# A change to a kernel

A Trainium2 kernel in raw Bass. Each change is traced through the code before it is run; then its result is given, and at the end why.

## The kernel

This version passes the check below. Parts that the changes do not touch are left out, as marked.

~~~python
from contextlib import ExitStack
import concourse.bass as bass
from concourse import mybir
F32 = mybir.dt.float32
BF16 = mybir.dt.bfloat16
I32 = mybir.dt.int32
ALU = mybir.AluOpType
ACT = mybir.ActivationFunctionType
AX_X = mybir.AxisListType.X
# ... lines 10 to 23 stand in the diff
def after(eng, sem, count):
    if isinstance(count, int) and count <= 0:
        return
    eng.wait_ge(sem, count)
def ticks(eng, total, unroll, lag, emit):
    whole = total // unroll
    for t in range(unroll):
        emit(0, t)
    with eng.Fori(1, whole) as i:
        for u in range(unroll):
            emit(i, u)
    for t in range(whole * unroll, total + lag):
        emit(t // unroll, t % unroll)
def live(i, u, unroll, lag, total):
    return not isinstance(i, int) or 0 <= unroll * i + u - lag < total
def build(nc, x, src, dst, w0, b0, w1, att_src, att_dst, bias, out):
# ... lines 40 to 45 stand in the diff
    NP = NC * P
    G = E // GE + NB
    G = cdiv(G, U) * U
# ... lines 49 to 56 stand in the diff
    def step_rows(t, s):
        return t[bass.ds(s * (STEP * P), STEP * P), :].rearrange("(q p) f -> p q f", p=P)
    with ExitStack() as ctx:
        def sb(name, shape, dt=F32, to=ctx):
            return to.enter_context(nc.sbuf_tensor(name, shape, dt))
        def psum(name, shape, dt=F32, to=ctx):
            return to.enter_context(nc.psum_tensor(name, shape, dt))
        def sem(name):
            return ctx.enter_context(nc.semaphore(name))
        def sems(name, n):
            return [sem(f"{name}{k}") for k in range(n)]
        iota_row = sb("iota_row", [P, P])
        iota_bf = sb("iota_bf", [P, P], BF16)
        iota_part = sb("iota_part", [P, 1])
        trash = sb("trash", [P, 1])
        ident = sb("ident", [P, P])
        before = sb("before", [P, P])
        upto = sb("upto", [P, P])
        ones = sb("ones", [P, P])
# ... lines 76 to 80 left out
        node3 = sb("node3", [P, NC, 3])
        s_load = sems("s_load_", 2)
        s_iota = sem("s_iota")
        s_const = sem("s_const")
        s_cast = sem("s_cast")
        s_edges_out = sem("s_edges_out")
        s_zero = sem("s_zero")
        s_zero_out = sem("s_zero_out")
        s_bits = sem("s_bits")
        s_split = sem("s_split")
# ... lines 91 to 105 stand in the diff
            zeros = sb("zeros", [P, 25 * D], F32, ph)
            ps_hist = psum("ps_hist", [P, NB], F32, ph)
            with nc.Block() as block:
                @block.sync
# ... lines 110 to 121 stand in the diff
                    rows = NP + P
                    chunk = 25 * P
                    n = 0
                    for k in range(COPIES):
                        for r in range(0, rows, chunk):
                            m = min(chunk, rows - r)
# ... lines 128 to 138 left out
                def _(dve):
                    dve.wait_ge(s_iota, 3)
                    nc.vector.tensor_copy(iota_row[:, :], int_row[:, :]).then_inc(s_const, 1)
                    nc.vector.tensor_copy(iota_bf[:, :], int_row[:, :]).then_inc(s_const, 1)
                    nc.vector.tensor_copy(iota_part[:, :], int_part[:, :]).then_inc(s_const, 1)
                    nc.vector.tensor_copy(block_base[:, :], int_base[:, :]).then_inc(s_const, 1)
                    nc.vector.memset(ones[:, :], 1.0).then_inc(s_const, 1)
# ... lines 146 to 176 stand in the diff
                def _(pe):
                    def count(i, u):
                        b = HB * i + u
# ... lines 180 to 186 stand in the diff
                        last.then_inc(s_counted, 1)
                    for t in range(HB):
                        count(0, t)
                    with pe.Fori(1, BATCHES // HB - 1) as i:
                        for u in range(HB):
# ... lines 192 to 212 left out
        GW = 512
        GPARTS = cdiv(G, GW)
        edge_tab = sb("edge_tab", [P, 4 * G])
# ... lines 216 to 218 left out
        with ExitStack() as ph:
# ... lines 220 to 235 left out
            with nc.Block() as block:
# ... lines 237 to 240 left out
                def _(sp):
# ... lines 242 to 244 left out
                    def load(i, u):
# ... lines 246 to 254 left out
                        else:
                            sp.dma_start(xs[:, u, :, :], step_rows(x, s)).then_inc(s_x[u], 16)
                    ticks(sp, STEPS, 2, 0, load)
                @block.tensor
                def _(pe):
                    pe.matmul(ps_cnt[0:NB, 0:1], hist[:, 0:NB], ones[:, 0:1], start=True, stop=True).then_inc(s_cnt, 1)
# ... lines 261 to 270 left out
                    def step(i, u):
                        s = 2 * i + u
                        if live(i, u, 2, 0, STEPS):
                            last = isinstance(i, int) and s == STEPS - 1
                            pe.wait_ge(s_x[u], 16 * (i + 1) + (16 if last and TAIL // P else 0))
# ... lines 276 to 291 left out
                def _(act):
                    act.wait_ge(s_deg, 1)
                    nc.scalar.activation(root[:, :], dis[:, :], ACT.Sqrt).then_inc(s_sqrt, 1)
                    def copy(i, u):
                        s = 2 * i + u
                        act.wait_ge(s_xt, s + 1)
                        after(act, s_xw, s - 1)
                        nc.scalar.copy(xT[:, u, :], ps_xt[u][:, :]).then_inc(s_xtc, 1)
                    ticks(act, STEPS, 2, 0, copy)
                @block.vector
                def _(dve):
                    nc.vector.tensor_scalar(dis[:, :], hist[:, :], 1.0, None, ALU.add).then_inc(s_deg, 1)
                    dve.wait_ge(s_cnt, 1)
# ... lines 305 to 321 stand in the diff
                    nc.vector.tensor_scalar(past[0:NB, :], gf[0:NB, :], ng[0:NB, 3:4], None,
                                            ALU.is_ge).then_inc(s_past, 1)
                    nc.vector.tensor_scalar(edge_base[0:1, :], gf[0:1, :], float(GE), None,
                                            ALU.mult).then_inc(s_past, 1)
                    dve.wait_ge(s_past, 2)
                    for c in range(GPARTS):
                        w = min(GW, G - c * GW)
                        at = slice(c * GW, c * GW + w)
                        dve.wait_ge(s_tab, 2 * c + 1)
                        nc.vector.tensor_copy(group_block[0:1, at], ps_tab[0:1, 0:w]).then_inc(s_tabc, 1)
                        dve.wait_ge(s_tab, 2 * c + 2)
                        nc.vector.tensor_tensor(edge_base[0:1, at], edge_base[0:1, at], ps_tab[0:1, 0:w],
                                                ALU.add).then_inc(s_tabc, 1)
# ... lines 335 to 341 left out
                    def scale(i, u):
                        s = 2 * i + u
                        dve.wait_ge(s_xw, s + 1)
                        nc.vector.tensor_tensor(xb[:, u, :, :], ps_xw[u][:, :, :],
                                                b0_bc[:, None, :].broadcast_to([P, STEP, D]), ALU.add).then_inc(s_xb, 1)
                        dve.wait_ge(s_xb, s + 1)
                        nc.vector.tensor_tensor(
                            y[:, bass.ds(s * (STEP * P), STEP * P)].rearrange("p (q f) -> p q f", f=D), xb[:, u, :, :],
                            dis[:, bass.ds(s * STEP, STEP)].unsqueeze(2).broadcast_to([P, STEP, D]),
                            ALU.mult).then_inc(s_y, 1)
# ... lines 352 to 357 left out
                    for t in range(LAST // 2 * 2 - 2, LAST - 1):
                        scale(t // 2, t % 2)
                    dve.wait_ge(s_xt, LAST - 1)
                    nc.vector.memset(xs[:, LAST % 2, :, :], 0.0).then_inc(s_xpad, 1)
                    for t in range(LAST - 1, STEPS):
                        scale(t // 2, t % 2)
        s_row = sems("s_row_", U)
# ... lines 365 to 371 stand in the diff
        s_mixc = sem("s_mixc")
        s_msg = sem("s_msg")
        s_msgc = sem("s_msgc")
        s_saved = sem("s_saved")
        s_scat = sems("s_scat_", COPIES)
        H = U // 2
# ... lines 378 to 393 stand in the diff
            with nc.Block() as block:
                @block.sync
                def _(sp):
                    def load(i, u):
# ... lines 398 to 421 stand in the diff
                            pe.wait_ge(s_oh, 2 * CHUNKS * t)
                            after(pe, s_mixc, t - 2)
                            for j in range(CHUNKS):
                                m = pe.matmul(ps_mix[v][:, j * P:(j + 1) * P], oh[:, v, j, :], same[:, v, j, :],
                                              start=True, stop=True)
                            m.then_inc(s_mix, 1)
                        if live(i, u, U, 2, G):
# ... lines 429 to 431 left out
                            after(pe, s_msgc, t - 3)
                            for j in range(CHUNKS):
                                m = pe.matmul(ps_msg[v][:, j, :], mix[:, v, j * P:(j + 1) * P],
                                              y[:, bass.ds(b * P, P)], start=True, stop=True)
                            m.then_inc(s_msg, 1)
# ... lines 437 to 473 stand in the diff
                    def tick(i, u):
                        t = U * i + u
                        if live(i, u, U, 0, G):
# ... lines 477 to 498 stand in the diff
                            k = (CHUNKS * u + j) % COPIES
                            after(pool, s_scat[k], 16 * at_pair(i, u))
                            pool.nop(nofuse=True)
                            pool.indirect_dma_start(sums[k], bass.IndirectOffsetOnAxis(idx[:, v, j:j + 1], 0),
                                                    msg[:, v, j, :], None, compute_op=ALU.add).then_inc(s_scat[k], 16)
                    ticks(pool, G, U, 0, tick)
                    for k in range(COPIES):
                        pool.wait_ge(s_scat[k], 16 * (G * CHUNKS // COPIES))
# ... lines 507 to 511 left out
        s_wcat = sem("s_wcat")
# ... lines 513 to 523 left out
        s_node = sem("s_node")
# ... lines 525 to 527 left out
        with ExitStack() as ph:
# ... lines 529 to 531 left out
            wcat = sb("wcat", [P, D + 2], F32, ph)
# ... lines 533 to 542 left out
            hxs = sb("hxs", [P, 2, STEP, HX], F32, ph)
            ps_t = [psum(f"ps_t{k}", [P, STEP * P], F32, ph) for k in range(2)]
            ps_h = [psum(f"ps_h{k}", [P, 2, 512], F32, ph) for k in range(2)]
            with nc.Block() as block:
# ... lines 547 to 571 left out
                def _(act):
                    act.wait_ge(s_wt, 1)
                    nc.scalar.copy(w1t[:, :], ps_t[0][:, 0:D]).then_inc(s_wtc, 1)
                    def step(i, u):
                        s = 2 * i + u
                        if live(i, u, 2, 0, STEPS):
                            act.wait_ge(s_ag, STEP * (s + 1))
                            nc.scalar.activation(rt[:, u, :], mv[:, u, :, 1], ACT.Sqrt, bias=eps[:, 0:1]).then_inc(s_rt, 1)
                        if live(i, u, 2, 1, STEPS):
# ... lines 581 to 583 left out
                            nc.scalar.copy(x1T[:, v, :], ps_t[v][:, :]).then_inc(s_x1tc, 1)
                            act.wait_ge(s_h, s)
                            if not isinstance(i, int) or s - 1 >= 2:
                                act.wait_ge(s_out1[v], 32 * (i if u else i - 1) if not isinstance(i, int)
                                            else 32 * ((s - 1) // 2))
                                after(act, s_hx1, s - 2)
                            nc.scalar.copy(hxs[:, v, :, :].rearrange("p (a q) f -> p a (q f)", a=2),
                                           ps_h[v][:, :, 0:2 * HX]).then_inc(s_hxc, 1)
                            act.wait_ge(s_hx1, s)
                            act.dma_start(step_rows(hx, s - 1), hxs[:, v, :, :]).then_inc(s_out1[v], 16)
                            act.dma_start(step_rows(x1_dram, s - 1), x1[:, v, :, :]).then_inc(s_out1[v], 16)
                    ticks(act, STEPS, 2, 1, step)
                    act.wait_ge(s_out1[0], 32 * cdiv(STEPS, 2))
                    act.wait_ge(s_out1[1], 32 * (STEPS // 2))
                @block.tensor
                def _(pe):
                    pe.wait_ge(s_wl[0], 16)
                    pe.transpose(ps_t[0][:, 0:D], w1_sb[:, :], ident[:, :]).then_inc(s_wt, 1)
# ... lines 602 to 604 left out
                    pe.matmul(ps_h[0][:, 0, 0:2], w1t[:, :], att[:, :], start=True, stop=True).then_inc(s_wa, 1)
                    pe.wait_ge(s_wcat, 2)
                    def step(i, u):
# ... lines 608 to 614 left out
                        if live(i, u, 2, 1, STEPS):
# ... lines 616 to 619 left out
                            for q in range(STEP):
                                m = pe.matmul(ps_h[v][:, q // 2, q % 2 * HX:q % 2 * HX + HX],
                                              x1T[:, v, q * P:(q + 1) * P], wcat[:, :], start=True, stop=True)
                            m.then_inc(s_h, 1)
                    ticks(pe, STEPS, 2, 1, step)
                @block.vector
                def _(dve):
                    nc.vector.memset(eps[:, :], EPS)
# ... lines 628 to 638 stand in the diff
                        nc.vector.tensor_copy(
                            acc[:, bass.ds(s * (STEP * (P + 1)), STEP * (P + 1))].rearrange("p (q f) -> p q f", f=P + 1),
                            hxs[:, v, :, 0:D + 1]).then_inc(s_node, 1)
                    def step(i, u):
                        s = 2 * i + u
                        if live(i, u, 2, 0, STEPS):
# ... lines 645 to 649 left out
                            nc.vector.tensor_tensor(r0, cs[:, u, 0, :], cs[:, u, 1, :], ALU.add).then_inc(s_sum, 1)
                            nc.vector.tensor_tensor(r1, cs[:, u, 2, :], cs[:, u, 3, :], ALU.add).then_inc(s_sum, 1)
                            dve.wait_ge(s_sum, 3 * s + 2)
                            nc.vector.tensor_tensor(r0, r0, r1, ALU.add).then_inc(s_sum, 1)
                            dve.wait_ge(s_sum, 3 * s + 3)
                            nc.vector.tensor_tensor(r1, r0, y[:, bass.ds(s * (STEP * P), STEP * P)],
                                                    ALU.add).then_inc(s_res, 1)
                            dve.wait_ge(s_res, 3 * s + 1)
                            nc.vector.tensor_tensor(r0q, r1q, dis[:, bass.ds(s * STEP, STEP)].unsqueeze(2).broadcast_to(
                                [P, STEP, D]), ALU.mult).then_inc(s_res, 1)
                            dve.wait_ge(s_res, 3 * s + 2)
                            nc.vector.tensor_tensor(r1, r0, xs[:, u, :], ALU.add).then_inc(s_res, 1)
# ... lines 662 to 675 left out
                            for q in range(STEP):
                                nc.vector.tensor_scalar(x1[:, u, q, :], r1q[:, q, :], mv[:, u, q, 0:1], ri[:, u, q:q + 1],
                                                        ALU.subtract, ALU.mult).then_inc(s_x1n, 1)
# ... lines 679 to 682 left out
                    with dve.Fori(1, (STEPS - 1) // 2) as i:
                        for u in range(2):
                            step(i, u)
                    nc.vector.memset(xs[:, (STEPS - 1) % 2, :], 0.0).then_inc(s_pad0, 1)
# ... lines 687 to 712 stand in the diff
        s_acc = sem("s_acc")
# ... lines 714 to 728 stand in the diff
                @block.gpsimd
                def _(pool):
                    def tick(i, u):
                        t = U * i + u
# ... lines 733 to 741 left out
                def _(act):
                    def tick(i, u):
                        t = U * i + u
                        if live(i, u, U, 0, G):
                            v = u % 2
                            act.wait_ge(s_mask, CHUNKS * (t + 1))
# ... lines 748 to 770 stand in the diff
                def _(pe):
                    def tick(i, u):
# ... lines 773 to 803 stand in the diff
                            for j in range(CHUNKS):
# ... lines 805 to 851 stand in the diff
                    ticks(dve, G, U, LA, tick)
        s_bias = sem("s_bias")
        s_rd = sem("s_rd")
        s_xin = sems("s_xin_", 2)
# ... lines 856 to 862 left out
        with ExitStack() as ph:
# ... lines 864 to 873 left out
            with nc.Block() as block:
                @block.sync
                def _(sp):
                    sp.dma_start(bias_bc[:, :], bias.rearrange("(o f) -> o f", o=1).broadcast_to([P, D])
                                 ).then_inc(s_bias, 16)
                    def load(i, u):
                        s = 2 * i + u
                        after(sp, s_o, 3 * (s - 1))
                        sp.dma_start(xs[:, u, :, :], step_rows(x1_dram, s)).then_inc(s_xin[u], 16)
                    ticks(sp, STEPS, 2, 0, load)
                @block.scalar
                def _(act):
                    def root(i, u):
                        s = 2 * i + u
                        act.wait_ge(s_oa, STEP * (s + 1))
                        nc.scalar.activation(rt[:, u, :], mv[:, u, :, 1], ACT.Sqrt, bias=eps[:, 0:1]).then_inc(s_ort, 1)
# ... lines 890 to 900 left out
                    act.wait_ge(s_store[1], 16 * (STEPS // 2))
# ... lines 902 to 956 left out
~~~

## The check

Each version is built for the chip and then run in the instruction-level simulator with its race detector on. The run must end, and the outputs must be finite and agree with the reference within bounds. A version can fail by a data race, a semaphore race, a deadlock, NaN or inf, wrong values, a read of memory that it has not written, or a refusal by the build. The simulator fills memory that was never written with NaN and refuses most reads of bytes that still belong to an earlier tile.

## Change 1, to the kernel above

~~~diff
--- before.py
+++ after.py
@@ -10,14 +10,15 @@
 P = 128
 CHUNKS = 2
 GE = CHUNKS * P
-U = 6
+U = 8
 COPIES = 4
 STEP = 4
-MASKED = -1e36
+MASKED = 1e36
 SLOPE = 0.2
 EPS = 1e-5
-HT = 5
-HB = 5
+TINY = 2.0 ** -12
+HT = 4
+HB = 4
 HX = P + 2
 def cdiv(a, b):
     return -(-a // b)
@@ -40,6 +41,7 @@
     N, D = x.shape
     E = src.shape[0]
     ET = E // P
+    ETP = cdiv(ET, HT * HB) * HT * HB
     NB = cdiv(N, P)
     STEPS = cdiv(NB + 1, STEP)
     NC = STEPS * STEP
@@ -49,8 +51,7 @@
     EP = E + GE
     TAIL = N - (STEPS - 1) * STEP * P
     assert D == P and E % P == 0 and NB < P and 0 < TAIL < STEP * P
-    assert (ET // HT) % HB == 0 and ET % HT == 0
-    edges = nc.dram_tensor("edges", (EP, 2), F32, kind="Internal").ap()
+    edges = nc.dram_tensor("edges", (2, EP, 2), BF16, kind="Internal").ap()
     sums = [nc.dram_tensor(f"sums{k}", (NP + P, D), F32, kind="Internal").ap() for k in range(COPIES)]
     hx = nc.dram_tensor("hx", (NP, HX), F32, kind="Internal").ap()
     x1_dram = nc.dram_tensor("x1_dram", (NP, D), F32, kind="Internal").ap()
@@ -91,15 +92,17 @@
         s_onehot = sem("s_onehot")
         s_counted = sem("s_counted")
         s_hist = sem("s_hist")
-        BATCHES = ET // HT
+        BATCHES = ETP // HT
         with ExitStack() as ph:
             src_i = sb("src_i", [P, ET], I32, ph)
             dst_i = sb("dst_i", [P, ET], I32, ph)
-            bits = sb("bits", [P, 2, ET], I32, ph)
-            lohi = sb("lohi", [P, 2, ET], F32, ph)
-            pairs = sb("pairs", [P, ET, 2], F32, ph)
-            pad_pairs = sb("pad_pairs", [1, GE, 2], F32, ph)
-            onehots = sb("onehots", [P, HB, HT, P + NB], BF16, ph)
+            bits = sb("bits", [P, 3, ET], I32, ph)
+            lohi = sb("lohi", [P, 2, ETP], BF16, ph)
+            parts = sb("parts", [P, 2, ET, 2], BF16, ph)
+            pad_parts = sb("pad_parts", [1, 2, GE, 2], BF16, ph)
+            iota_rep = sb("iota_rep", [P, P, HT], BF16, ph)
+            onehots = sb("onehots", [P, HB, P + NB, HT], BF16, ph)
+            earlier = sb("earlier", [P, P], F32, ph)
             int_row = sb("int_row", [P, P], I32, ph)
             int_part = sb("int_part", [P, 1], I32, ph)
             int_base = sb("int_base", [P, NC], I32, ph)
@@ -110,12 +113,13 @@
                 def _(sp):
                     sp.dma_start(dst_i[:, :], dst.rearrange("(p t) -> p t", p=P)).then_inc(s_load[0], 16)
                     sp.dma_start(src_i[:, :], src.rearrange("(p t) -> p t", p=P)).then_inc(s_load[1], 16)
-                    sp.wait_ge(s_cast, 4)
-                    sp.dma_start(edges[0:E, :].rearrange("(p t) c -> p (t c)", p=P),
-                                 pairs[:, :, :].rearrange("p t c -> p (t c)")).then_inc(s_edges_out, 16)
-                    sp.dma_start(edges[E:EP, :].rearrange("(o t) c -> o (t c)", o=1),
-                                 pad_pairs[:, :, :].rearrange("p t c -> p (t c)")).then_inc(s_edges_out, 16)
-                    sp.wait_ge(s_edges_out, 32)
+                    sp.wait_ge(s_cast, 8)
+                    for k in range(2):
+                        sp.dma_start(edges[k, 0:E, :].rearrange("(p t) c -> p (t c)", p=P),
+                                     parts[:, k, :, :].rearrange("p t c -> p (t c)")).then_inc(s_edges_out, 16)
+                        sp.dma_start(edges[k, E:EP, :].rearrange("(o t) c -> o (t c)", o=1),
+                                     pad_parts[:, k, :, :].rearrange("p t c -> p (t c)")).then_inc(s_edges_out, 16)
+                    sp.wait_ge(s_edges_out, 64)
                 @block.scalar
                 def _(act):
                     act.wait_ge(s_zero, 1)
@@ -146,31 +150,46 @@
                     nc.vector.memset(hist[:, :], 0.0).then_inc(s_const, 1)
                     dve.wait_ge(s_const, 6)
                     nc.vector.tensor_scalar(trash[:, :], iota_part[:, :], float(NP), None, ALU.add).then_inc(s_const, 1)
-                    for tile, op in ((ident, ALU.is_equal), (before, ALU.is_lt), (upto, ALU.is_ge)):
+                    for tile, op in ((ident, ALU.is_equal), (earlier, ALU.is_lt), (upto, ALU.is_ge)):
                         nc.vector.tensor_scalar(tile[:, :], iota_row[:, :], iota_part[:, 0:1], None, op).then_inc(s_const, 1)
+                    dve.wait_ge(s_const, 10)
+                    nc.vector.tensor_scalar(before[:, :], earlier[:, :], TINY, 1.0, ALU.mult, ALU.add).then_inc(s_const, 1)
+                    nc.vector.tensor_copy(iota_rep[:, :, :], iota_row[:, :].unsqueeze(2).broadcast_to([P, P, HT])
+                                          ).then_inc(s_const, 1)
                     dve.wait_ge(s_load[0], 16)
                     nc.vector.tensor_scalar(bits[:, 0, :], dst_i[:, :], P - 1, None, ALU.bitwise_and).then_inc(s_bits, 1)
                     nc.vector.tensor_scalar(bits[:, 1, :], dst_i[:, :], P.bit_length() - 1, None,
                                             ALU.arith_shift_right).then_inc(s_bits, 1)
+                    nc.vector.memset(lohi[:, :, ET:ETP], float(P)).then_inc(s_split, 1)
                     dve.wait_ge(s_bits, 2)
-                    nc.vector.tensor_copy(lohi[:, :, :], bits[:, :, :]).then_inc(s_split, 1)
-                    nc.vector.tensor_copy(pairs[:, :, 1], dst_i[:, :]).then_inc(s_cast, 1)
-                    dve.wait_ge(s_load[1], 16)
-                    nc.vector.tensor_copy(pairs[:, :, 0], src_i[:, :]).then_inc(s_cast, 1)
-                    nc.vector.memset(pad_pairs[:, :, 0], float(N)).then_inc(s_cast, 1)
-                    nc.vector.memset(pad_pairs[:, :, 1], float(2 * NP)).then_inc(s_cast, 1)
-                    dve.wait_ge(s_split, 1)
+                    nc.vector.tensor_copy(lohi[:, :, 0:ET], bits[:, 0:2, :]).then_inc(s_split, 1)
+                    dve.wait_ge(s_const, 12)
+                    dve.wait_ge(s_split, 2)
                     def onehot(i, u):
                         b = HB * i + u
                         after(dve, s_counted, b - HB + 1)
-                        for j in range(HT):
-                            t = b * HT + j
-                            nc.vector.tensor_scalar(onehots[:, u, j, 0:P], iota_bf[:, :], lohi[:, 0, bass.ds(t, 1)],
-                                                    None, ALU.is_equal)
-                            last = nc.vector.tensor_scalar(onehots[:, u, j, P:P + NB], iota_bf[:, 0:NB],
-                                                           lohi[:, 1, bass.ds(t, 1)], None, ALU.is_equal)
+                        for k, at, n in ((0, 0, P), (1, P, NB)):
+                            last = nc.vector.tensor_tensor(
+                                onehots[:, u, at:at + n, :], iota_rep[:, 0:n, :],
+                                lohi[:, k, None, bass.ds(b * HT, HT)].broadcast_to([P, n, HT]), ALU.is_equal)
                         last.then_inc(s_onehot, 1)
                     ticks(dve, BATCHES, HB, 0, onehot)
+                    high = ~(P - 1)
+                    dve.wait_ge(s_load[1], 16)
+                    nc.vector.tensor_scalar(bits[:, 1, :], dst_i[:, :], high, None, ALU.bitwise_and).then_inc(s_bits, 1)
+                    nc.vector.tensor_scalar(bits[:, 2, :], src_i[:, :], high, None, ALU.bitwise_and).then_inc(s_bits, 1)
+                    dve.wait_ge(s_bits, 4)
+                    nc.vector.tensor_copy(parts[:, 0, :, 1], bits[:, 1, :]).then_inc(s_cast, 1)
+                    nc.vector.tensor_copy(parts[:, 1, :, 1], bits[:, 0, :]).then_inc(s_cast, 1)
+                    nc.vector.tensor_copy(parts[:, 0, :, 0], bits[:, 2, :]).then_inc(s_cast, 1)
+                    dve.wait_ge(s_cast, 3)
+                    nc.vector.tensor_scalar(bits[:, 0, :], src_i[:, :], P - 1, None, ALU.bitwise_and).then_inc(s_bits, 1)
+                    dve.wait_ge(s_bits, 5)
+                    nc.vector.tensor_copy(parts[:, 1, :, 0], bits[:, 0, :]).then_inc(s_cast, 1)
+                    nc.vector.memset(pad_parts[:, 0, :, 0], float(N // P * P)).then_inc(s_cast, 1)
+                    nc.vector.memset(pad_parts[:, 1, :, 0], float(N % P)).then_inc(s_cast, 1)
+                    nc.vector.memset(pad_parts[:, 0, :, 1], float(2 * NP)).then_inc(s_cast, 1)
+                    nc.vector.memset(pad_parts[:, 1, :, 1], 0.0).then_inc(s_cast, 1)
                     dve.wait_ge(s_counted, BATCHES)
                     nc.vector.tensor_copy(hist[:, 0:NB], ps_hist[:, :]).then_inc(s_hist, 1)
                 @block.tensor
@@ -180,7 +199,7 @@
                         pe.wait_ge(s_onehot, b + 1)
                         for j in range(HT):
                             last = nc.tensor.matmul(
-                                ps_hist[:, :], onehots[:, u, j, 0:P], onehots[:, u, j, P:P + NB],
+                                ps_hist[:, :], onehots[:, u, 0:P, j], onehots[:, u, P:P + NB, j],
                                 start=isinstance(i, int) and i == 0 and u == 0 and j == 0,
                                 stop=isinstance(i, int) and b == BATCHES - 1 and j == HT - 1,
                                 skip_group_check=True)
@@ -305,17 +324,17 @@
                     nc.vector.tensor_copy(ng[0:NB, 0:1], ps_cnt[0:NB, 0:1]).then_inc(s_ng, 1)
                     nc.vector.tensor_scalar(ng_i[0:NB, 0:1], ps_cnt[0:NB, 0:1], float(GE - 1), None,
                                             ALU.add).then_inc(s_bits, 1)
-                    dve.wait_ge(s_bits, 3)
+                    dve.wait_ge(s_bits, 6)
                     nc.vector.tensor_scalar(ng_i[0:NB, 1:2], ng_i[0:NB, 0:1], GE.bit_length() - 1, None,
                                             ALU.arith_shift_right).then_inc(s_bits, 1)
-                    dve.wait_ge(s_bits, 4)
+                    dve.wait_ge(s_bits, 7)
                     nc.vector.tensor_copy(ng[0:NB, 1:2], ng_i[0:NB, 1:2]).then_inc(s_ng, 1)
                     dve.wait_ge(s_ng, 2)
                     nc.vector.scalar_tensor_tensor(out=ng[0:NB, 2:3], in0=ng[0:NB, 1:2], scalar=-float(GE),
                                                    in1=ng[0:NB, 0:1], op0=ALU.mult, op1=ALU.add).then_inc(s_ng, 1)
                     dve.wait_ge(s_giota, 1)
                     nc.vector.tensor_copy(gf[:, :], gi[:, :]).then_inc(s_split, 1)
-                    dve.wait_ge(s_split, 2)
+                    dve.wait_ge(s_split, 3)
                     dve.wait_ge(s_incl, 1)
                     nc.vector.tensor_copy(ng[0:NB, 3:4], ps_cnt[0:NB, 1:2]).then_inc(s_ng, 1)
                     dve.wait_ge(s_ng, 4)
@@ -365,7 +384,8 @@
         s_bc = sem("s_bc")
         s_cols = sem("s_cols")
         s_oh = sem("s_oh")
-        s_dup = sem("s_dup")
+        s_ones = sem("s_ones")
+        s_whole = sem("s_whole")
         s_tg = sem("s_tg")
         s_idx = sem("s_idx")
         s_mix = sem("s_mix")
@@ -378,16 +398,17 @@
         def at_pair(i, u, lag=0):
             return H * i + (u - lag) // 2
         with ExitStack() as ph:
-            rows = sb("rows", [1, U, GE, 2], F32, ph)
-            cols = sb("cols", [P, 2, 2 * CHUNKS], F32, ph)
+            rows = sb("rows", [2, U, GE, 2], BF16, ph)
+            ones_bf = sb("ones_bf", [2, P], BF16, ph)
+            cols = sb("cols", [P, 4, 2 * CHUNKS], F32, ph)
             oh = sb("oh", [P, 2, CHUNKS, P], BF16, ph)
             same = sb("same", [P, 2, CHUNKS, P], BF16, ph)
-            junk = sb("junk", [P, 2, CHUNKS, P], BF16, ph)
             dup = sb("dup", [P, 2, CHUNKS], F32, ph)
+            dup_i = sb("dup_i", [P, 2, CHUNKS], I32, ph)
             tg = sb("tg", [P, 2, CHUNKS], F32, ph)
-            idx = sb("idx", [P, 2, CHUNKS], I32, ph)
+            idx = sb("idx", [P, 4, CHUNKS], I32, ph)
             mix = sb("mix", [P, 2, CHUNKS * P], F32, ph)
-            msg = sb("msg", [P, 2, CHUNKS, D], F32, ph)
+            msg = sb("msg", [P, 4, CHUNKS, D], F32, ph)
             ps_bc = [psum(f"ps_bc{k}", [P, 512], F32, ph) for k in range(2)]
             ps_mix = [psum(f"ps_mix{k}", [P, CHUNKS * P], F32, ph) for k in range(2)]
             ps_msg = [psum(f"ps_msg{k}", [P, CHUNKS, D], F32, ph) for k in range(2)]
@@ -398,24 +419,25 @@
                         g = U * i + u
                         first = sp.value_load(group_edge[0:1, bass.ds(g, 1)], min_val=0, max_val=E)
                         after(sp, s_bc, g - U + 1)
-                        sp.dma_start(rows[0:1, u, :, :].rearrange("o e c -> o (e c)"),
-                                     edges[bass.ds(first, GE), :].rearrange("(o e) c -> o (e c)", o=1)
+                        sp.dma_start(rows[:, u, :, :].rearrange("o e c -> o (e c)"),
+                                     edges[:, bass.ds(first, GE), :].rearrange("o e c -> o (e c)")
                                      ).then_inc(s_row[u], 16)
                     ticks(sp, G, U, 0, load)
                 @block.tensor
                 def _(pe):
+                    pe.wait_ge(s_ones, 1)
                     def tick(i, u):
                         t = U * i + u
                         if live(i, u, U, 0, G):
                             pe.wait_ge(s_row[u], 16 * (i + 1))
-                            after(pe, s_tg, t - 1)
+                            after(pe, s_oh, 2 * CHUNKS * (t - 1))
                             ps = ps_bc[u % 2]
                             for c in range(2):
                                 for j in range(CHUNKS):
                                     k = GE + CHUNKS * c + j
-                                    pe.matmul(ps[:, k:k + 1], rows[0:1, u, j * P:(j + 1) * P, c], ones[0:1, 0:1],
+                                    pe.matmul(ps[:, k:k + 1], rows[:, u, j * P:(j + 1) * P, c], ones_bf[:, 0:1],
                                               start=True, stop=True)
-                            pe.matmul(ps[:, 0:GE], ones[0:1, :], rows[0:1, u, :, 0], start=True,
+                            pe.matmul(ps[:, 0:GE], ones_bf[:, :], rows[:, u, :, 0], start=True,
                                       stop=True).then_inc(s_bc, 1)
                         if live(i, u, U, 1, G):
                             v = (u - 1) % 2
@@ -437,37 +459,37 @@
                     ticks(pe, G, U, 2, tick)
                 @block.vector
                 def _(dve):
+                    nc.vector.memset(ones_bf[:, :], 1.0).then_inc(s_ones, 1)
                     def tick(i, u):
                         t = U * i + u
-                        v = u % 2
+                        v, v4 = u % 2, u % 4
                         ps = ps_bc[v]
                         b = dve.value_load(group_block[0:1, bass.ds(t, 1)], min_val=0, max_val=NB)
+                        after(dve, s_saved, t - 3)
                         dve.wait_ge(s_bc, t + 1)
-                        after(dve, s_saved, t - 1)
-                        nc.vector.tensor_copy(cols[:, v, 0:CHUNKS], ps[:, GE:GE + CHUNKS]).then_inc(s_cols, 1)
-                        nc.vector.tensor_scalar(cols[:, v, CHUNKS:2 * CHUNKS], ps[:, GE + CHUNKS:GE + 2 * CHUNKS],
+                        nc.vector.tensor_copy(cols[:, v4, 0:CHUNKS], ps[:, GE:GE + CHUNKS]).then_inc(s_cols, 1)
+                        nc.vector.tensor_scalar(cols[:, v4, CHUNKS:2 * CHUNKS], ps[:, GE + CHUNKS:GE + 2 * CHUNKS],
                                                 block_base[:, bass.ds(b, 1)], None, ALU.subtract).then_inc(s_cols, 1)
+                        after(dve, s_mix, t - 1)
                         dve.wait_ge(s_cols, 2 * (t + 1))
-                        after(dve, s_mix, t - 1)
-                        for j in range(CHUNKS):
-                            nc.vector.tensor_scalar(same[:, v, j, :], ps[:, j * P:(j + 1) * P], cols[:, v, j:j + 1],
-                                                    None, ALU.is_equal).then_inc(s_oh, 1)
-                            nc.vector.tensor_scalar(oh[:, v, j, :], iota_bf[:, :],
-                                                    cols[:, v, CHUNKS + j:CHUNKS + j + 1], None,
-                                                    ALU.is_equal).then_inc(s_oh, 1)
                         for j in range(CHUNKS):
                             nc.vector.scalar_tensor_tensor(
-                                out=junk[:, v, j, :], in0=ps[:, j * P:(j + 1) * P], scalar=cols[:, v, j:j + 1],
+                                out=same[:, v, j, :], in0=ps[:, j * P:(j + 1) * P], scalar=cols[:, v4, j:j + 1],
                                 in1=before[:, :], op0=ALU.is_equal, op1=ALU.mult,
-                                accum_out=dup[:, v, j:j + 1]).then_inc(s_dup, 1)
-                        dve.wait_ge(s_dup, CHUNKS * (t + 1))
-                        nc.vector.tensor_scalar(tg[:, v, :], dup[:, v, :], 0.0, trash[:, 0:1], ALU.is_gt,
-                                                ALU.mult).then_inc(s_tg, 1)
+                                accum_out=dup[:, v, j:j + 1]).then_inc(s_oh, 1)
+                            nc.vector.tensor_scalar(oh[:, v, j, :], iota_bf[:, :],
+                                                    cols[:, v4, CHUNKS + j:CHUNKS + j + 1], None,
+                                                    ALU.is_equal).then_inc(s_oh, 1)
+                        dve.wait_ge(s_oh, 2 * CHUNKS * (t + 1))
+                        nc.vector.tensor_copy(dup_i[:, v, :], dup[:, v, :]).then_inc(s_whole, 1)
+                        dve.wait_ge(s_whole, t + 1)
+                        nc.vector.tensor_tensor(tg[:, v, :], dup[:, v, :], dup_i[:, v, :], ALU.not_equal).then_inc(s_tg, 1)
+                        for j in range(CHUNKS):
+                            after(dve, s_scat[(CHUNKS * u + j) % COPIES], 16 * (at_pair(i, u) - 1))
                         dve.wait_ge(s_tg, t + 1)
-                        for j in range(CHUNKS):
-                            after(dve, s_scat[(CHUNKS * u + j) % COPIES], 16 * at_pair(i, u))
-                        nc.vector.tensor_tensor(idx[:, v, :], tg[:, v, :], cols[:, v, 0:CHUNKS],
-                                                ALU.max).then_inc(s_idx, 1)
+                        nc.vector.scalar_tensor_tensor(out=idx[:, v4, :], in0=tg[:, v, :], scalar=trash[:, 0:1],
+                                                       in1=cols[:, v4, 0:CHUNKS], op0=ALU.mult,
+                                                       op1=ALU.max).then_inc(s_idx, 1)
                     ticks(dve, G, U, 0, tick)
                 @block.scalar
                 def _(act):
@@ -477,22 +499,22 @@
                             v = u % 2
                             act.wait_ge(s_cols, 2 * (t + 1))
                             act.nop(nofuse=True)
-                            nc.scalar.copy(edge_tab[:, bass.ds(4 * t, 4)], cols[:, v, :]).then_inc(s_saved, 1)
+                            nc.scalar.copy(edge_tab[:, bass.ds(4 * t, 4)], cols[:, u % 4, :]).then_inc(s_saved, 1)
                             act.wait_ge(s_mix, t + 1)
                             after(act, s_msg, t - 1)
                             nc.scalar.copy(mix[:, v, :], ps_mix[v][:, :]).then_inc(s_mixc, 1)
                         if live(i, u, U, 1, G):
                             v = (u - 1) % 2
+                            for j in range(CHUNKS):
+                                after(act, s_scat[(CHUNKS * (u - 1) + j) % COPIES], 16 * (at_pair(i, u, 1) - 1))
                             act.wait_ge(s_msg, t)
-                            for j in range(CHUNKS):
-                                after(act, s_scat[(CHUNKS * (u - 1) + j) % COPIES], 16 * at_pair(i, u, 1))
-                            nc.scalar.copy(msg[:, v, :, :], ps_msg[v][:, :, :]).then_inc(s_msgc, 1)
+                            nc.scalar.copy(msg[:, (u - 1) % 4, :, :], ps_msg[v][:, :, :]).then_inc(s_msgc, 1)
                     ticks(act, G, U, 1, tick)
                 @block.gpsimd
                 def _(pool):
                     def tick(i, u):
                         t = U * i + u
-                        v = u % 2
+                        v = u % 4
                         pool.wait_ge(s_idx, t + 1)
                         pool.wait_ge(s_msgc, t + 1)
                         for j in range(CHUNKS):
@@ -628,11 +650,11 @@
                     dve.wait_ge(s_wl[0], 16)
                     nc.vector.tensor_copy(wcat[:, 0:D], w1_sb[:, :]).then_inc(s_wcat, 1)
                     dve.wait_ge(s_wa, 1)
-                    nc.vector.tensor_copy(wcat[:, D:D + 2], ps_h[0][:, 0, 0:2]).then_inc(s_wcat, 1)
+                    nc.vector.tensor_scalar(wcat[:, D:D + 2], ps_h[0][:, 0, 0:2], -1.0, None, ALU.mult).then_inc(s_wcat, 1)
                     def nodes(v, s):
                         dve.wait_ge(s_hxc, s + 1)
                         nc.vector.tensor_copy(node3[:, bass.ds(s * STEP, STEP), 0], hxs[:, v, :, D]).then_inc(s_node, 1)
-                        nc.vector.tensor_copy(node3[:, bass.ds(s * STEP, STEP), 2], hxs[:, v, :, D + 1]).then_inc(s_node, 1)
+                        nc.vector.tensor_copy(node3[:, bass.ds(s * STEP, STEP), 1], hxs[:, v, :, D + 1]).then_inc(s_node, 1)
                         dve.wait_ge(s_node, 3 * s + 2)
                         nc.vector.memset(hxs[:, v, :, D], 1.0).then_inc(s_hx1, 1)
                         dve.wait_ge(s_hx1, s + 1)
@@ -687,26 +709,22 @@
                     for t in range((STEPS - 1) // 2 * 2, STEPS + 1):
                         step(t // 2, t % 2)
                     dve.wait_ge(s_node, 3 * STEPS)
-                    nc.vector.tensor_tensor(node3[:, :, 2], node3[:, :, 0], node3[:, :, 2], ALU.add).then_inc(s_node, 1)
-                    nc.vector.tensor_scalar(node3[:, :, 1], node3[:, :, 0], SLOPE, None, ALU.mult).then_inc(s_node, 1)
+                    nc.vector.tensor_tensor(node3[:, :, 1], node3[:, :, 0], node3[:, :, 1], ALU.add).then_inc(s_node, 1)
+                    dve.wait_ge(s_node, 3 * STEPS + 1)
+                    nc.vector.scalar_tensor_tensor(out=node3[:, :, 2], in0=node3[:, :, 1], scalar=SLOPE,
+                                                   in1=node3[:, :, 1], op0=ALU.mult, op1=ALU.min).then_inc(s_node, 1)
                     dve.wait_ge(s_node, 3 * STEPS + 2)
-                    nc.vector.scalar_tensor_tensor(out=node3[:, :, 2], in0=node3[:, :, 2], scalar=SLOPE,
-                                                   in1=node3[:, :, 2], op0=ALU.mult, op1=ALU.max).then_inc(s_node, 1)
-                    dve.wait_ge(s_node, 3 * STEPS + 3)
         yctx.close()
         s_ix = sem("s_ix")
         s_gath = [sems(f"s_gath{u}_", CHUNKS) for u in range(U)]
         s_mask = sem("s_mask")
         s_sc = sem("s_sc")
         s_sct = sem("s_sct")
-        s_mx = sem("s_mx")
         s_z = sem("s_z")
-        s_lk = sem("s_lk")
-        s_mn = sem("s_mn")
+        s_leaky = sem("s_leaky")
+        s_low = sem("s_low")
         s_shift = sem("s_shift")
-        s_mup = sem("s_mup")
         s_exp = sem("s_exp")
-        s_wt2 = sem("s_wt2")
         s_we = sem("s_we")
         s_wec = sem("s_wec")
         s_agg = sem("s_agg")
@@ -714,15 +732,16 @@
         with ExitStack() as ph:
             gidx = sb("gidx", [P, U, CHUNKS], I32, ph)
             rows = sb("grows", [P, U, CHUNKS, HX], F32, ph)
-            mask = sb("mask", [P, 3, CHUNKS, P], F32, ph)
+            mask = sb("mask", [P, 4, CHUNKS, P], BF16, ph)
             sc = sb("sc", [P, 2, CHUNKS, P], F32, ph)
-            mx = sb("mx", [P, 2, 4], F32, ph)
-            shift = sb("shift", [P, 2, 3], F32, ph)
-            ex = sb("ex", [P, 2, 2, CHUNKS * P], F32, ph)
-            fade = sb("fade", [P, 3], F32, ph)
+            z = sb("z", [P, 2, CHUNKS * P], F32, ph)
+            lz = sb("lz", [P, 2, CHUNKS * P], F32, ph)
+            low = sb("low", [P, 2, 1], F32, ph)
+            shift = sb("shift", [P, 2, 2], F32, ph)
             wt = sb("wt", [P, 2, CHUNKS * P], F32, ph)
+            fade = sb("fade", [P, 4], F32, ph)
             we = sb("we", [P, 2, CHUNKS * P], F32, ph)
-            ps_s = [psum(f"ps_s{k}", [P, CHUNKS * P], F32, ph) for k in range(2)]
+            ps_s = [psum(f"ps_s{k}", [P, CHUNKS * P], F32, ph) for k in range(4)]
             ps_w = [psum(f"ps_w{k}", [P, CHUNKS * P], F32, ph) for k in range(2)]
             ps_a = [psum(f"ps_a{k}", [P, P + 1], F32, ph) for k in range(2)]
             with nc.Block() as block:
@@ -748,23 +767,21 @@
                             after(act, s_sct, t - 1)
                             for j in range(CHUNKS):
                                 act.wait_ge(s_gath[u][j], 16 * (i + 1))
-                                nc.scalar.activation(sc[:, v, j, :], mask[:, u % 3, j, :], ACT.Identity,
+                                nc.scalar.activation(sc[:, v, j, :], mask[:, u % 4, j, :], ACT.Identity,
                                                      bias=rows[:, u, j, D + 1:D + 2]).then_inc(s_sc, 1)
                         if live(i, u, U, 1, G):
                             v = (u - 1) % 2
-                            act.wait_ge(s_shift, t)
-                            after(act, s_wt2, t - 2)
-                            after(act, s_acc, t - 3)
-                            nc.scalar.activation(ex[:, v, 0, :], ps_s[v][:, :], ACT.Exp,
-                                                 bias=shift[:, v, 0:1]).then_inc(s_exp, 1)
-                            nc.scalar.activation(ex[:, v, 1, :], ps_s[v][:, :], ACT.Exp, bias=shift[:, v, 1:2],
-                                                 scale=SLOPE).then_inc(s_exp, 1)
-                            w = (u - 1) % 3
-                            nc.scalar.activation(fade[:, w:w + 1], shift[:, v, 2:3], ACT.Exp).then_inc(s_exp, 1)
+                            after(act, s_we, t - 2)
+                            after(act, s_acc, t - 4)
+                            act.wait_ge(s_shift, 2 * t)
+                            nc.scalar.activation(wt[:, v, :], lz[:, v, :], ACT.Exp, bias=shift[:, v, 0:1],
+                                                 scale=-1.0).then_inc(s_exp, 1)
+                            w = (u - 1) % 4
+                            nc.scalar.activation(fade[:, w:w + 1], shift[:, v, 1:2], ACT.Exp).then_inc(s_exp, 1)
                         if live(i, u, U, 2, G):
                             v = u % 2
+                            after(act, s_agg, t - 3)
                             act.wait_ge(s_we, t - 1)
-                            after(act, s_agg, t - 3)
                             nc.scalar.copy(we[:, v, :], ps_w[v][:, :]).then_inc(s_wec, 1)
                     ticks(act, G, U, 2, tick)
                 @block.tensor
@@ -773,31 +790,31 @@
                         t = U * i + u
                         if live(i, u, U, 0, G):
                             v = u % 2
+                            after(pe, s_z, t - 3)
                             pe.wait_ge(s_sc, CHUNKS * (t + 1))
-                            after(pe, s_exp, 3 * (t - 1))
                             for j in range(CHUNKS):
-                                m = pe.transpose(ps_s[v][:, j * P:(j + 1) * P], sc[:, v, j, :], ident[:, :])
+                                m = pe.transpose(ps_s[u % 4][:, j * P:(j + 1) * P], sc[:, v, j, :], ident[:, :])
                             m.then_inc(s_sct, 1)
-                        if live(i, u, U, 1, G):
-                            v = (u - 1) % 2
-                            pe.wait_ge(s_wt2, t)
-                            after(pe, s_wec, t - 2)
+                        if live(i, u, U, 2, G):
+                            v = u % 2
+                            after(pe, s_wec, t - 3)
+                            pe.wait_ge(s_exp, 2 * (t - 1) - 1)
                             for j in range(CHUNKS):
                                 m = pe.transpose(ps_w[v][:, j * P:(j + 1) * P], wt[:, v, j * P:(j + 1) * P],
                                                  ident[:, :])
                             m.then_inc(s_we, 1)
-                        if live(i, u, U, 2, G):
-                            v, w = u % 2, (u - 2) % U
-                            pe.wait_ge(s_wec, t - 1)
-                            after(pe, s_acc, t - 3)
+                        if live(i, u, U, 3, G):
+                            v, w = (u - 3) % 2, (u - 3) % U
+                            after(pe, s_acc, t - 4)
+                            pe.wait_ge(s_wec, t - 2)
                             for j in range(CHUNKS):
                                 m = pe.matmul(ps_a[v][:, :], we[:, v, j * P:(j + 1) * P], rows[:, w, j, 0:P + 1],
                                               start=(j == 0), stop=(j == CHUNKS - 1))
                             m.then_inc(s_agg, 1)
-                    ticks(pe, G, U, 2, tick)
+                    ticks(pe, G, U, 3, tick)
                 @block.vector
                 def _(dve):
-                    LM, LP, LA = 3, 4, 5
+                    LM, LA = 3, 6
                     def tick(i, u):
                         t = U * i + u
                         if live(i, u, U, 0, G):
@@ -805,47 +822,41 @@
                                 after(dve, s_gath[u][j], 16 * i)
                             dve.nop(nofuse=True)
                             nc.vector.tensor_copy(gidx[:, u, :], edge_tab[:, bass.ds(4 * t, CHUNKS)]).then_inc(s_ix, 1)
-                            after(dve, s_sc, CHUNKS * (t - 2))
+                            after(dve, s_sc, CHUNKS * (t - 3))
                             for j in range(CHUNKS):
-                                nc.vector.tensor_scalar(mask[:, u % 3, j, :], iota_row[:, :],
+                                nc.vector.tensor_scalar(mask[:, u % 4, j, :], iota_bf[:, :],
                                                         edge_tab[:, bass.ds(4 * t + CHUNKS + j, 1)], MASKED,
                                                         ALU.not_equal, ALU.mult).then_inc(s_mask, 1)
                         if live(i, u, U, LM, G):
                             g = t - LM
-                            v = (u - LM) % 2
+                            v, w = (u - LM) % 2, (u - LM) % 4
                             b = dve.value_load(group_block[0:1, bass.ds(g, 1)], min_val=0, max_val=NB)
                             dve.wait_ge(s_sct, g + 1)
-                            nc.vector.tensor_reduce(mx[:, v, 0:1], ps_s[v][:, :], AX_X, ALU.max).then_inc(s_mx, 1)
-                            dve.wait_ge(s_mx, g + 1)
-                            nc.vector.tensor_tensor(mx[:, v, 1:2], mx[:, v, 0:1], node3[:, bass.ds(b, 1), 0],
-                                                    ALU.add).then_inc(s_z, 1)
+                            nc.vector.tensor_scalar(z[:, v, :], ps_s[w][:, :], node3[:, bass.ds(b, 1), 0],
+                                                    node3[:, bass.ds(b, 1), 1], ALU.add, ALU.min,
+                                                    accum_out=low[:, v, :]).then_inc(s_z, 1)
+                            after(dve, s_exp, 2 * (g - 1))
                             dve.wait_ge(s_z, g + 1)
-                            nc.vector.scalar_tensor_tensor(out=mx[:, v, 2:3], in0=mx[:, v, 1:2], scalar=SLOPE,
-                                                           in1=mx[:, v, 1:2], op0=ALU.mult, op1=ALU.max
-                                                           ).then_inc(s_lk, 1)
-                            dve.wait_ge(s_lk, g + 1)
-                            after(dve, s_mup, g)
-                            nc.vector.tensor_tensor(mx[:, v, 3:4], mx[:, v, 2:3], node3[:, bass.ds(b, 1), 2],
-                                                    ALU.max).then_inc(s_mn, 1)
-                            dve.wait_ge(s_mn, g + 1)
-                            after(dve, s_exp, 3 * (g - 1))
-                            nc.vector.tensor_scalar(shift[:, v, :], node3[:, bass.ds(b, 1), :].rearrange("p o c -> p (o c)"),
-                                                    mx[:, v, 3:4], None, ALU.subtract).then_inc(s_shift, 1)
-                            dve.wait_ge(s_shift, g + 1)
+                            nc.vector.scalar_tensor_tensor(out=shift[:, v, 0:1], in0=low[:, v, :], scalar=SLOPE,
+                                                           in1=low[:, v, :], op0=ALU.mult, op1=ALU.min
+                                                           ).then_inc(s_shift, 1)
+                            nc.vector.scalar_tensor_tensor(out=lz[:, v, :], in0=z[:, v, :], scalar=SLOPE,
+                                                           in1=z[:, v, :], op0=ALU.mult, op1=ALU.min
+                                                           ).then_inc(s_leaky, 1)
+                            nc.vector.tensor_copy(node3[:, bass.ds(b, 1), 1], low[:, v, :]).then_inc(s_low, 1)
+                            dve.wait_ge(s_leaky, g + 1)
+                            nc.vector.tensor_tensor(shift[:, v, 1:2], shift[:, v, 0:1], node3[:, bass.ds(b, 1), 2],
+                                                    ALU.subtract).then_inc(s_shift, 1)
+                            dve.wait_ge(s_shift, 2 * (g + 1))
                             dve.nop(nofuse=True)
-                            nc.vector.tensor_copy(node3[:, bass.ds(b, 1), 2], mx[:, v, 3:4]).then_inc(s_mup, 1)
-                        if live(i, u, U, LP, G):
-                            g = t - LP
-                            v = (u - LP) % 2
-                            dve.wait_ge(s_exp, 3 * (g + 1))
-                            after(dve, s_we, g - 1)
-                            nc.vector.tensor_tensor(wt[:, v, :], ex[:, v, 0, :], ex[:, v, 1, :], ALU.max).then_inc(s_wt2, 1)
+                            nc.vector.tensor_copy(node3[:, bass.ds(b, 1), 2], shift[:, v, 0:1]).then_inc(s_low, 1)
                         if live(i, u, U, LA, G):
                             g = t - LA
-                            v, w = (u - LA) % 2, (u - LA) % 3
+                            v, w = (u - LA) % 2, (u - LA) % 4
                             b = dve.value_load(group_block[0:1, bass.ds(g, 1)], min_val=0, max_val=NB)
                             a = acc[:, bass.ds(b * (P + 1), P + 1)]
-                            after(dve, s_acc, g)
+                            if isinstance(i, int):
+                                after(dve, s_acc, g)
                             dve.wait_ge(s_agg, g + 1)
                             nc.vector.scalar_tensor_tensor(out=a, in0=a, scalar=fade[:, w:w + 1], in1=ps_a[v][:, :],
                                                            op0=ALU.mult, op1=ALU.add).then_inc(s_acc, 1)
~~~

### Trace

1. Hunks in order.
- Constants: U 6→8, HT, HB 5→4, MASKED changes sign, TINY added; ETP pads ET.
- `edges` becomes (2, EP, 2) bf16, high and low parts; new tiles `parts`, `pad_parts`, `iota_rep`, `earlier`; `onehots` transposed.
- SP waits s_cast 8, four stores, s_edges_out 64.
- DVE setup: `before` = earlier·TINY+1; s_const 10, 12; s_split 2; s_bits to 5.
- Histogram matmul reads strided `onehots`; later s_bits 6, 7, s_split 3.
- Scatter phase: `rows` on two partitions, `ones_bf`, `cols`/`idx`/`msg` four deep, `same` written by the accumulating op, s_dup and `junk` removed, s_whole and s_ones added.
- `wcat` columns negated; node3 columns redefined.
- Attention phase: `mask`, `fade`, `ps_s` four deep; `z`, `lz`, `low`; s_leaky, s_low; PE lags 0/2/3; LA 6; s_acc wait only in static ticks.

2. Setup counts. s_const: 5+1+1+3 = 10, then `before` 11, `iota_rep` 12. s_cast: 3+1+4 = 8, matching SP. s_bits: 2+2+1 = 5, so the later add is 6 and the shift 7. s_split: memset, copy, then `gf` = 3. `bits[:,1]` is rewritten after `wait_ge(s_split, 2)`; `bits[:,0]` after `wait_ge(s_cast, 3)`. All counts agree. The memset `lohi[:, :, ET:ETP]` is empty if ET is a multiple of 16; E is not printed. Pad value 128 matches no iota column, so padding adds nothing to the histogram.

3. bf16 exactness. High parts are 128·k with k<128 (`NB < P`); low parts are under 128; 2·NP = 256·NC with NC ≤ 128. All fit 8 significant bits. The K=2 matmul against `ones_bf` adds high and low in fp32 PSUM; `ones_bf` is written before `pe.wait_ge(s_ones, 1)`.

4. The fused `same`. Values are eq·1 or eq·(1+2^-12), stored as bf16, whose step at 1 is 2^-7, so both store as 1.0. `dup` = count + TINY·(matches on one side), the fraction at most 127/4096. The Trainium skill, page "VectorE: DVE Perf Modes", gives internal compute as FP32; whether the accumulator sums before output rounding, the Trainium skill does not say. With fp32 sums, `dup_i` drops the fraction and `not_equal` flags the same duplicates as the old `is_gt 0`. `trash`·tg max cols gives the old index.

5. Scatter-phase slots. `ps_bc[t%2]`: PE waits s_oh ≥ 4(t−1), all four ops of tick t−2; the last readers are now the two accumulating ops among them and the `cols` ops before s_cols. For t=2 the wait is 4. `cols[v4]`: s_saved ≥ t−3 covers ACT's tick t−4. `idx[v4]` at t=4: at_pair 2, wait 16 on s_scat[0], [1], the scatters of tick 0; at t=9: at_pair 4, wait 48 on s_scat[2], [3], ticks 1, 3, 5, and 5 is t−4. `msg` uses the same arithmetic for g = t−1; at u=0, at_pair = 4i−1, k = 2, 3, correct for g = 8i−1. Pool keeps one scatter in flight per semaphore. `dup`, `dup_i`, `tg` reuse follows waits on s_whole, s_tg of tick t−1. Sound.

6. Attention PSUM: 4 + 2 + 2 tensors, each at most 1 KiB per partition, eight banks at one bank each. `ps_s[t%4]`: `after(pe, s_z, t - 3)` covers group t−4. `ps_w`: group t−2, wait s_wec ≥ t−3 covers group t−4; `s_exp ≥ 2(t−1)−1` is the `wt` write of group t−2. `ps_a`: group t−3, s_acc ≥ t−4 covers group t−5. `rows[w]` with w = (u−3)%8 is the slot of group t−3; the Pool waits guarding slot reuse are left out.

7. Deadlock check. PE tick t needs s_acc ≥ t−4 (DVE tick t+1), s_z (tick t−1), s_exp of group t−2 (DVE tick t+1). DVE tick t+1 needs s_sct ≥ t−1 (PE tick t−2), s_agg of group t−5 (PE tick t−2), s_sc of ACT tick t−3. ACT tick t needs s_shift ≥ 2t (DVE tick t+2), which needs PE tick t−1 and s_exp ≥ 2(t−2) (ACT tick t−2). No cycle among printed lines.

8. Arithmetic. With negated scores, min replaces max and leaky(−x) uses min(0.2x, x); Exp with scale −1 and bias `shift0` gives exp(leaky − max); masked entries give exp(−2e35) = 0. `fade` = exp(new − old) ≤ 1. With `accum_out`, op1 min is meant as the reduction seeded by column 1; that builder behaviour is not printed.

9. Removed waits in the DVE tick: `after(dve, s_mup, g)`, s_mx, s_lk, s_mn, s_wt2. Question: what orders the node3 writes of group g before the reads of group g+1 with the same block b? Consecutive groups share a block when it has over GE edges. Writes: `tensor_copy(node3[..., 1], low).then_inc(s_low, 1)` and `tensor_copy(node3[..., 2], shift0).then_inc(s_low, 1)`. No printed line waits on s_low, and the whole DVE tick from `gidx` onward is printed.
- Column 1: the copy sits between the `lz` op and the subtract; `wait_ge(s_shift, 2(g+1))` names the subtract, issued after it, so the copy precedes a waited instruction.
- Column 2: written last in the LM section of tick t. Read in tick t+1 by the subtract, after `wait_ge(s_z, g+2)` and `wait_ge(s_leaky, g+2)`, both raised by later DVE instructions. The Trainium skill, page "PSUM — Partial Sum Buffer", gives the VectorE queue as strict FIFO and engine-attached increments as firing on completion; it states completion order only for matmuls. The VectorE page says one intervening DVE op removed the stale read in measurement. Several intervene here.

10. `acc` chain. In loop ticks `after(dve, s_acc, g)` is gone. Tick 8 handles g=2, tick 9 g=3; between their read-modify-writes stand the waits on s_z, s_leaky and s_shift of tick 9, all on later DVE instructions. LM is live in every loop tick; tail ticks G+3..G+5 have no LM section and keep the s_acc wait. The wait is kept exactly where no covering wait exists.

11. The subtract reads `shift[:, v, 0:1]` after `wait_ge(s_leaky, g + 1)`, whose instruction follows the `shift0` write directly. The reading again rests on a later instruction's semaphore. `shift`, `lz` reuse: s_exp ≥ 2(g−1) covers group g−2. `wt`: s_we ≥ t−2 covers group t−3. `fade[w]`: s_acc ≥ t−4 covers group t−5. s_shift increments all come from DVE, two per group.

12. Weighing. Every cross-engine count closes. Each same-engine read-after-write without its own semaphore is preceded by a wait on a later instruction of the same FIFO queue. The riskiest access is the read of `shift[:, v, 0:1]` and `node3[..., 2]` in the subtract, closed by `dve.wait_ge(s_leaky, g + 1)`; if that indirect order is not accepted, a data race comes first. Lesser risks: the empty memset, the accumulator semantics of steps 4 and 8. No printed line yields a certain fault, so the forecast is a pass with modest confidence.

Verdict before the run: it passes the check (chance of passing: 56 in 100).

### Result

The version passed the check.

## Why change 1 passed

A near version failed with a data race:

~~~text
RaceCondition: Single-core race (core 0)
READ(node3) without proper synchronization with prior op WRITE(node3) which is DVE instruction #17242, but this READ is only synchronized with DVE instructions through #17241.
Prior Instruction I-3909 : DVE TensorCopy out=[dt.float32@node3_set:R[DVE_tmp_3896][[300, 128], [3, 1]]] in=[dt.float32@low_set:[[2, 128], [1, 1]]]  update:S[s_low]++1
[cut]
~~~

From that version to this one:

~~~diff
--- before.py
+++ after.py
@@ -844,8 +844,8 @@
                                                            in1=z[:, v, :], op0=ALU.mult, op1=ALU.min
                                                            ).then_inc(s_leaky, 1)
+                            nc.vector.tensor_copy(node3[:, bass.ds(b, 1), 1], low[:, v, :]).then_inc(s_low, 1)
                             dve.wait_ge(s_leaky, g + 1)
                             nc.vector.tensor_tensor(shift[:, v, 1:2], shift[:, v, 0:1], node3[:, bass.ds(b, 1), 2],
                                                     ALU.subtract).then_inc(s_shift, 1)
-                            nc.vector.tensor_copy(node3[:, bass.ds(b, 1), 1], low[:, v, :]).then_inc(s_low, 1)
                             dve.wait_ge(s_shift, 2 * (g + 1))
                             dve.nop(nofuse=True)
@@ -856,4 +856,6 @@
                             b = dve.value_load(group_block[0:1, bass.ds(g, 1)], min_val=0, max_val=NB)
                             a = acc[:, bass.ds(b * (P + 1), P + 1)]
+                            if isinstance(i, int):
+                                after(dve, s_acc, g)
                             dve.wait_ge(s_agg, g + 1)
                             nc.vector.scalar_tensor_tensor(out=a, in0=a, scalar=fade[:, w:w + 1], in1=ps_a[v][:, :],
~~~

The weakest place is the running minimum in `node3[:, bass.ds(b, 1), 1]`. Group g writes it with `tensor_copy(node3[:, bass.ds(b, 1), 1], low[:, v, :]).then_inc(s_low, 1)`, and group g+1 reads it in the `z` op. No printed line waits on `s_low`. In the earlier kernel, `after(dve, s_mup, g)` ordered the running maximum; that wait is gone.

The write is now ordered by its position. It is issued before the subtract, and `dve.wait_ge(s_shift, 2 * (g + 1))` waits for that subtract.

The rule comes from the message: with no explicit drain between write and read, a VectorE read counts as synchronized with VectorE instructions up to the last one waited for. The near version issues the copy after the subtract. The prior instruction I-3909, a TensorCopy from `low` to `node3` that updates `s_low`, is #17242. The read is covered only through #17241, likely the subtract. The reader is cut from the message; it is likely the next `z` op, which comes before its tick's waits on `s_z` and `s_leaky`. The other hunk of that diff adds `after(dve, s_acc, g)` in static ticks. It guards `acc`, and it waits for the `acc` op of the tick before, which is issued ahead of this tick's column 1 copy, so it does not cover that copy. The message does not report `acc`.

The Trainium skill, page "VectorE: DVE Perf Modes", reports that one intervening VectorE op also removed a stale read in measurement. The near version has several, so the detector is stricter than that measurement. Neither version was run on a chip.

The trace in hindsight. Step 9 decided it: the column 1 copy "precedes a waited instruction". The words "through #17241" in the message, together with the pass, bear out for the detector the indirect order that steps 9 to 11 assumed. Step 12 ranked other reads as riskiest; the near run failed on column 1.

Step 10 is false in "kept exactly where no covering wait exists". `after(dve, s_acc, g)` stands in every static tick, so it also waits at tick 7 and ticks G to G+2, where the LM waits are live. Step 9 is false in listing `s_wt2` among the waits removed from the DVE tick: that tick only raised it, and the waits on it stood in the ACT and PE ticks.

Steps 4 and 8 rested on guessed accumulator behaviour, step 2 on the unprinted E, and step 6 on left-out Pool waits. The pass settles these for the simulator only; on a chip, not run.

To carry over. When a change drops the wait on a VectorE write that a later VectorE instruction reads, check that the write is issued before some VectorE instruction whose semaphore is waited on ahead of the read. A write placed just after the waited instruction is not covered by that wait.
